# A change to a kernel

A Trainium2 kernel in raw Bass. Each change is traced through the code before it is run; then its result is given, and at the end why.

## The inputs

The reference program's inputs, by name, type and shape:

~~~text
L0_attn_hidden_states: float32 [2, 2048, 128]
L0_attn_rel_pos: float32 [1]
L0_attn_Wq: float32 [128, 128]
L0_attn_Wk: float32 [128, 128]
L0_attn_Wv: float32 [128, 128]
L0_attn_Wo: float32 [128, 128]
L0_ffn_Wg: float32 [128, 8]
L0_ffn_W1: float32 [8, 128, 256]
L0_ffn_W2: float32 [8, 256, 128]
~~~

## The kernel

This version passes the check below. Parts that the changes do not touch are left out, as marked.

~~~python
from contextlib import ExitStack
import concourse.bass as bass
from concourse import mybir
F32 = mybir.dt.float32
F32R = mybir.dt.float32r
U32 = mybir.dt.uint32
ALU = mybir.AluOpType
ACT = mybir.ActivationFunctionType
AX_X = mybir.AxisListType.X
P = 128
HEADS = 8
DH = P // HEADS
CHUNK = 64
PAIRS = HEADS // 2
PW = 2 * DH
TILE = 512
GROUPS = TILE // P
CHUNKS = TILE // CHUNK
TILES = 8
BATCHES = 2
PER_BATCH = TILES // BATCHES
EXPERTS = 8
TOP = 2
HIDDEN = 256
HALVES = HIDDEN // P
LN_EPS = 1e-5
TOP_EPS = 1e-8
PARTS = 4
PER_PART = EXPERTS // PARTS
# ... lines 30 to 39 stand in the diff
C_EVEN = C_DK + P
# ... lines 41 to 45 left out
def place(s):
    return (s % BATCHES) * PER_BATCH + s // BATCHES
def buffers(s):
# ... lines 49 to 55 stand in the diff
    with ExitStack() as ctx:
        def sb(name, shape, dt=F32):
            return ctx.enter_context(nc.sbuf_tensor(name, shape, dt))
        def sem(name):
            return ctx.enter_context(nc.semaphore(name))
# ... lines 61 to 78 stand in the diff
        scale = sb("scale", [P, 2, EXPERTS, TILE])
        act_place = act_sf[:].rearrange("p a r h t -> p (a r h t)")
        scale_place = scale[:, 0].rearrange("p e t -> p (e t)")
        taken = {"act": 0, "scale": 0}
        def two(name, width, where):
# ... lines 84 to 91 stand in the diff
        k_d = [b.rearrange("p (g d) -> p g d", d=P) for b in two("k_d", TILE, "scale")]
        v_flat = two("v_z", GROUPS * PAIRS * 4 * DH, "scale")
        v_z = [b.rearrange("p (n h d) -> p n h d", h=4, d=DH) for b in v_flat]
# ... lines 95 to 113 stand in the diff
        root = sb("root", [P, GROUPS, TOP])
# ... lines 115 to 118 left out
        w1_in = late[:, 0:EXPERTS * HIDDEN].rearrange("p (e h) -> p e h", h=HIDDEN)
        w2_in = late[:, EXPERTS * HIDDEN:2 * EXPERTS * HIDDEN].rearrange("p (n d) -> p n d", d=P)
# ... lines 121 to 124 left out
        h_ps = ctx.enter_context(nc.psum_tensor("h_ps", [P, 2, HALVES, TILE], F32))
        y_ps = ctx.enter_context(nc.psum_tensor("y_ps", [P, TILE], F32))
        bank = [ctx.enter_context(nc.psum_tensor(f"bank{i}", [P, TILE], F32)) for i in range(3)]
        b0 = (bank[0][:], h_ps[:, 0, 0])
        b1 = (bank[1][:], h_ps[:, 0, 1])
        b2 = (bank[2][:], h_ps[:, 1, 0])
        out_bank = (bank[1][:], h_ps[:, 1, 0])
# ... lines 132 to 164 stand in the diff
            sem("combine_ready"), sem("root_t_done"), sem("root_t_ready"), sem("root_stored"))
        scale_loaded = [[sem(f"scale_loaded{i}{j}") for j in range(PARTS)] for i in range(2)]
        h_done, act_s_ready, act_hi_ready, act_f_ready = (
            sem("h_done"), sem("act_s_ready"), sem("act_hi_ready"), sem("act_f_ready"))
        pool_low_ready, dve_low_ready = sem("pool_low_ready"), sem("dve_low_ready")
# ... lines 170 to 188 stand in the diff
            return HALVES * (u + 1) - dve_lows(u)
        block = ctx.enter_context(nc.Block())
        @block.sync
        def _(sp):
            def load(s):
# ... lines 194 to 199 stand in the diff
                    for j in range(PARTS):
                        sp.wait_ge(scale_loaded[s % 2][j], DMA * (s // 2))
                sp.dma_start(scratch[s % 2].rearrange("(r p) -> r p", p=P), combine_t[:]).then_inc(root_stored, DMA)
                sp.wait_ge(root_stored, DMA * (s + 1))
# ... lines 204 to 210 stand in the diff
                        sp.wait_ge(act_s_ready, EXPERTS * (s - 2) + PER_PART * (j + 1))
                    part = slice(j * row // PARTS, (j + 1) * row // PARTS)
                    sp.dma_start(scale[:, s % 2].rearrange("p e n -> p (e n)")[:, part],
                                 scratch[s % 2, part].partition_broadcast(P)).then_inc(scale_loaded[s % 2][j], DMA)
# ... lines 215 to 226 stand in the diff
                if f >= 1:
# ... lines 228 to 233 stand in the diff
            sp.wait_ge(out_stored, DMA * TILES)
        @block.tensor
        def _(pe):
            def keep_warm(n):
                for _ in range(n):
                    pe.matmul(y_ps[:, 0:P], zeros[:], zeros[:], start=True, stop=True)
# ... lines 240 to 246 stand in the diff
                elif u == 1:
                    pe.wait_ge(x2_ready, 2)
                    pe.wait_ge(x_hi_ready, 2)
                    pe.wait_ge(x_lo_ready, 2)
                else:
                    if e == 0:
                        pe.wait_ge(x_hi_ready, f + 1)
                        pe.wait_ge(x_lo_ready, f + 1)
                    pe.wait_ge(act_s_ready, u - 1)
# ... lines 256 to 264 stand in the diff
                if u == 0:
                    pe.wait_ge(w2_high, 1)
# ... lines 267 to 277 left out
                for n in range(HALVES):
# ... lines 279 to 307 stand in the diff
                last.then_inc(kt_done, 1)
            def scores(s, pairs):
# ... lines 310 to 316 left out
                for g in range(GROUPS):
                    for c in range(2):
                        for pair in pairs:
                            rows = slice(PW * pair, PW * (pair + 1))
                            last = pe.matmul(score_bank(s, pair)[CHUNK * c:CHUNK * (c + 1), P * g:P * (g + 1)],
# ... lines 322 to 324 left out
            def state_updates(s):
                b = buffers(s)
# ... lines 327 to 333 stand in the diff
                            rows = slice(CHUNK * c, CHUNK * (c + 1))
                            cols = slice(PW * pair, PW * (pair + 1))
                            last = pe.matmul(chunk_bank(s, c)[cols, PW * g:PW * (g + 1)], k_d[b][rows, g, cols],
# ... lines 337 to 351 left out
            def outputs_before(s):
                b = buffers(s)
                pe.wait_ge(state_ready, s + 1)
                for g in range(GROUPS):
                    for c in range(2):
                        for pair in range(PAIRS):
                            rows = slice(PW * pair, PW * (pair + 1))
                            last = pe.matmul(chunk_bank(s, c)[rows, CHUNK * g:CHUNK * (g + 1)],
                                             state[rows, s % 2, :, 2 * g + c], chunk_of(q_d[b][rows], 2 * g + c),
                                             start=False, stop=(g == GROUPS - 1), skip_group_check=True)
                last.then_inc(av_done, 1)
            def project_out(s):
                b = buffers(s)
                pe.wait_ge(o_t_ready, s + 1)
                if s >= 3:
                    pe.wait_ge(root_t_ready, s)
# ... lines 368 to 400 stand in the diff
                    pe.wait_ge(out_ready, s - 2)
                pe.transpose(root_bank[buffers(s)][0:EXPERTS * GROUPS, 0:P], combine_r[:].rearrange("p e g -> p (e g)"),
                             ident).then_inc(root_t_done, 1)
            def transpose_y(f):
# ... lines 405 to 412 left out
                for g in range(GROUPS):
                    last = pe.transpose(b1[0][:, P * g:P * (g + 1)], y_t[:, g], ident)
                last.then_inc(yt_done, 1)
# ... lines 416 to 423 stand in the diff
                        project_v(a)
# ... lines 425 to 436 left out
                if p < TILES:
# ... lines 438 to 444 stand in the diff
                        transpose_roots(p)
# ... lines 446 to 489 stand in the diff
                    if EXPERTS * f + e >= 2:
# ... lines 491 to 497 left out
            transpose_y(TILES - 1)
# ... lines 499 to 528 stand in the diff
                if before(s):
                    dve.wait_ge(av_done, before(s))
                nc.vector.tensor_tensor(
                    q_d[b].rearrange("p (c i) -> p c i", i=CHUNK), b2[b].rearrange("p (c i) -> p c i", i=CHUNK),
                    cst[:, C_DQ:C_DQ + CHUNK].unsqueeze(1).to_broadcast([P, CHUNKS, CHUNK]), ALU.mult
                ).then_inc(q_d_ready, 1)
            def decay_k(s):
                b = buffers(s)
                dve.wait_ge(kt_done, s + 1)
                if before(s):
                    dve.wait_ge(u_done, before(s))
                nc.vector.tensor_tensor(
                    k_d[b], b0[b].rearrange("p (g d) -> p g d", d=P),
                    cst[:, C_DK:C_DK + P].unsqueeze(1).to_broadcast([P, GROUPS, P]), ALU.mult
                ).then_inc(k_d_ready, 1)
# ... lines 544 to 565 left out
            def scan_states(s):
                r = s % 2
                dve.wait_ge(update_ready, 2 * (s + 1))
                if s >= 2:
                    dve.wait_ge(av_done, s - 1)
                nc.vector.tensor_tensor_scan(state[:, r].rearrange("p e c -> p (e c)"),
                                             cst[:, C_SDECAY:C_SDECAY + PW * (CHUNKS + 1)],
# ... lines 573 to 595 stand in the diff
                dve.wait_ge(expd_ready, s + 1)
                for g in range(GROUPS):
                    last = nc.vector.max(best[:, g], expd[:, g])
# ... lines 599 to 613 left out
                nc.vector.tensor_tensor(
                    chosen[:].rearrange("p g k e -> p (g k) e"), iota,
# ... lines 616 to 623 stand in the diff
                dve.wait_ge(root_ready, s + 1)
                dve.wait_ge(choose_step, CHOOSE_STEPS * (s + 1))
# ... lines 626 to 654 left out
            def add_experts(f):
# ... lines 656 to 658 left out
                nc.vector.tensor_tensor(out_sb[:], b1[0].rearrange("p (g d) -> p g d", d=P), x_all[:, f % X_RING],
                                        ALU.add).then_inc(out_ready, 1)
            nc.vector.memset(zeros[:], 0.0).then_inc(zeroed, 1)
# ... lines 662 to 700 stand in the diff
            for f in range(TILES):
# ... lines 702 to 745 left out
            low(UNITS - 1)
# ... lines 747 to 771 stand in the diff
                if before(s):
# ... lines 773 to 775 left out
            def copy_k(s):
                act.wait_ge(k_done, s + 1)
                nc.scalar.copy(k_t[buffers(s)], b0[buffers(s)]).then_inc(k_t_ready, 1)
# ... lines 779 to 789 stand in the diff
                if before(s):
                    act.wait_ge(wo_done, before(s))
                for c in range(2):
                    last = nc.scalar.copy(o_t[b][:, :, c],
                                          chunk_bank(s, c)[:, 0:TILE // 2].rearrange("p (g i) -> p g i", i=CHUNK))
# ... lines 795 to 803 stand in the diff
                    act.wait_ge(choose_step, CHOOSE_STEPS * s)
                nc.scalar.activation(expd[:], logits[:], ACT.Exp).then_inc(expd_ready, 1)
            def copy_roots(s):
                act.wait_ge(root_t_done, s + 1)
                if s >= 1:
                    act.wait_ge(root_stored, DMA * s)
                nc.scalar.copy(combine_t[:], root_bank[buffers(s)][0:EXPERTS * GROUPS, 0:P]).then_inc(root_t_ready, 1)
# ... lines 811 to 824 left out
            def copy_y(f):
                act.wait_ge(y_done, EXPERTS * (f + 1))
                if f >= 1:
                    act.wait_ge(yt_done, f)
# ... lines 829 to 874 stand in the diff
                    copy_k(a)
# ... lines 876 to 883 stand in the diff
# ... lines 884 to 887 left out
# ... lines 888 to 895 stand in the diff
                    copy_o(a)
                square(u + 7)
            copy_y(TILES - 1)
# ... lines 899 to 926 stand in the diff
# ... lines 927 to 933 left out
# ... lines 934 to 946 stand in the diff
                a, p, u = f + AHEAD + 1, f + AHEAD, EXPERTS * f
# ... lines 948 to 963 left out
def constant_table():
    import numpy as np
# ... lines 966 to 971 stand in the diff
    t[:, C_DECAY:C_DECAY + HEADS * CHUNK] = np.tile(decay.transpose(1, 0, 2).reshape(CHUNK, -1), (2, 1))
# ... lines 973 to 982 left out
def kernel(**inputs):
# ... lines 984 to 987 left out
# ... lines 988 to 993 stand in the diff
    out = nc.dram_tensor("out", arrays["x"].shape, F32, kind="ExternalOutput").ap()
    build(nc, scratch=scratch, out=out, **args)
    result = run_bass_kernel_spmd(nc, [arrays], core_ids=[0])
    return result.results[0]["out"]
~~~

## The check

Each version is built for the chip and then run in the instruction-level simulator with its race detector on. The run must end, and the outputs must be finite and agree with the reference within bounds. A version can fail by a data race, a semaphore race, a deadlock, NaN or inf, wrong values, a read of memory that it has not written, or a refusal by the build. The simulator fills memory that was never written with NaN and refuses most reads of bytes that still belong to an earlier tile. The race detector takes semaphore waits and drains, with what follows from them, as order. Queue order serves between TensorE's matmuls and transposes, except in the row-tile case below; on another engine it does not order a compute instruction's write after an earlier compute instruction's read, whatever the distance. It also counts as data races, when nothing orders them, two engines on one PSUM bank and 32-partition quadrant, reads included; two matmuls from different row tiles of one tiling mode into one bank and quadrant; and two Pool instructions in which different Q7 cores both read or both write the same 16 partitions, the cores being counted from each operand's start partition. A wait on an engine's compute instruction covers its earlier compute instructions. Most reads of SBUF or PSUM bytes last written under another tensor's name are refused, padding included.

## Change 1, to the kernel above

~~~diff
--- before.py
+++ after.py
@@ -30,10 +30,13 @@
 DMA = 16
 AHEAD = 2
 X_RING = 6
-XN2_RING = 3
+XT_RING = 3
+X2T_RING = 3
+STAT_RING = 4
 LAG = 3
 SHARED_FROM = 5
-C_IDENT = 0
+C_CENTER = 0
+C_IDENT = C_CENTER + P
 C_DECAY = C_IDENT + P
 C_DQ = C_DECAY + HEADS * CHUNK
 C_DK = C_DQ + CHUNK
@@ -49,7 +52,7 @@
     return 1 if s == 1 else 0
 def before(s):
     return 0 if s < 2 else 1 if s == 2 else s
-def build(nc, x, wq, wk, wv, wo, wg, w1, w2, constants, scratch, out):
+def build(nc, x, x_tr, wq, wk, wv, wo, wg, w1, w2, constants, scratch, out):
     x_t = x.rearrange("b (t g p) d -> (b t) p g d", g=GROUPS, p=P)
     out_t = out.rearrange("b (t g p) d -> (b t) p g d", g=GROUPS, p=P)
     row = EXPERTS * TILE
@@ -61,18 +64,19 @@
         cst = sb("cst", [P, C_ALL])
         w_attn = sb("w_attn", [P, 4, P])
         wg_in = sb("wg_in", [P, EXPERTS])
-        wg_hi, wg_lo = (sb(n, [P, EXPERTS], F32R) for n in ("wg_hi", "wg_lo"))
+        w_center = sb("w_center", [P, 3, P])
+        wg_parts = sb("wg_parts", [P, 2, EXPERTS], F32R)
         w1_hi, w1_lo = (sb(n, [P, EXPERTS, HIDDEN], F32R) for n in ("w1_hi", "w1_lo"))
         w2_hi, w2_lo = (sb(n, [P, EXPERTS * HALVES, P], F32R) for n in ("w2_hi", "w2_lo"))
         x_all = sb("x_all", [P, X_RING, GROUPS, P])
+        x_t_in = sb("x_t_in", [P, XT_RING, TILE])
         minus_half = sb("minus_half", [P, GROUPS])
         half = sb("half", [P, GROUPS * TOP])
-        stats = sb("stats", [P, 2, 2, GROUPS, 6])
-        moments = sb("moments", [P, 2, 2, GROUPS, 2])
-        variance = sb("variance", [P, 2, 2, GROUPS])
-        minus_mean = sb("minus_mean", [P, 2, 2, GROUPS])
-        rstd = sb("rstd", [P, 2, 2, GROUPS])
-        shift = sb("shift", [P, 2, 2, GROUPS])
+        stats = sb("stats", [P, 2, STAT_RING, GROUPS, 6])
+        moments = sb("moments", [P, 2, STAT_RING, GROUPS, 2])
+        variance = sb("variance", [P, 2, STAT_RING, GROUPS])
+        rstd = sb("rstd", [P, 2, STAT_RING, GROUPS])
+        precision = sb("precision", [P, STAT_RING, GROUPS])
         act_hi, act_lo = (sb(n, [P, 4, HALVES, TILE], F32R) for n in ("act_hi", "act_lo"))
         act_sf = sb("act_sf", [P, 2, 2, HALVES, TILE])
         act_s, act_f = act_sf[:, 0], act_sf[:, 1]
@@ -84,8 +88,6 @@
             at = taken[where]
             taken[where] = at + width
             return sb(name, [P, width])[:], (act_place if where == "act" else scale_place)[:, at:at + width]
-        xn1 = [b.rearrange("p (g d) -> p g d", d=P) for b in two("xn1", TILE, "scale")]
-        xn1_t = two("xn1_t", TILE, "scale")
         q_m = [b.rearrange("p (n t) -> p n t", n=2) for b in two("q_m", 2 * TILE, "scale")]
         q_d = two("q_d", TILE, "act")
         k_t = two("k_t", TILE, "scale")
@@ -95,19 +97,20 @@
         attn = [b.rearrange("p (n g j i) -> p n g j i", n=PAIRS, j=2, i=CHUNK)
                 for b in two("attn", HEADS * GROUPS * CHUNK, "act")]
         o_t = [b.rearrange("p (g c i) -> p g c i", c=2, i=CHUNK) for b in two("o_t", TILE, "act")]
-        xn2 = [b.rearrange("p (g d) -> p g d", d=P) for b in two("xn2", TILE, "act")]
         update = sb("update", [P, BATCHES, PW, CHUNKS + 1])
         state = sb("state", [P, BATCHES, PW, CHUNKS + 1])
-        x_hi = sb("x_hi", [P, XN2_RING, TILE], F32R)
-        x_lo = sb("x_lo", [P, XN2_RING, TILE], F32R)
+        x_hi = sb("x_hi", [P, X2T_RING, TILE], F32R)
+        x_lo = sb("x_lo", [P, X2T_RING, TILE], F32R)
         top = sb("top", [P, GROUPS])
+        logit_sum = sb("logit_sum", [P, GROUPS, EXPERTS])
+        shifted = sb("shifted", [P, GROUPS, EXPERTS])
         logits = sb("logits", [P, GROUPS, EXPERTS])
         expd = sb("expd", [P, GROUPS, EXPERTS])
         total = sb("total", [P, GROUPS])
         best = sb("best", [P, GROUPS, 8])
         best_at = sb("best_at", [P, GROUPS, 8], U32)
         best_f = sb("best_f", [P, GROUPS, TOP])
-        denom = sb("denom", [P, 2, GROUPS])
+        denom = sb("denom", [P, 3, GROUPS])
         r_denom = sb("r_denom", [P, GROUPS])
         chosen = sb("chosen", [P, GROUPS, TOP, EXPERTS])
         share = sb("share", [P, GROUPS, TOP])
@@ -132,33 +135,34 @@
         t2_bank = (bank[2][:], h_ps[:, 1, 1])
         route_bank = (bank[2][:], y_ps[:])
         root_bank = (bank[1][:], y_ps[:])
+        center_bank = (y_ps[:], h_ps[:, 1, 1])
         def score_bank(s, pair):
             return (b0, b1)[pair % 2][buffers(s)]
         def chunk_bank(s, c):
             return (b2, b0)[c][buffers(s)]
         ident = cst[:, C_IDENT:C_IDENT + P]
         first_loaded = sem("first_loaded")
+        center_loaded, w_center_done, w_center_ready = sem("center_loaded"), sem("w_center_done"), sem("w_center_ready")
         w1_loaded, w2_loaded, wg_loaded = sem("w1_loaded"), sem("w2_loaded"), sem("wg_loaded")
-        w1_high, wg_high, w2_high = sem("w1_high"), sem("wg_high"), sem("w2_high")
-        w1_low, wg_low, w2_low = sem("w1_low"), sem("wg_low"), sem("w2_low")
+        piece_done, piece_high, piece_low = sem("piece_done"), sem("piece_high"), sem("piece_low")
+        w2_high, w2_low = sem("w2_high"), sem("w2_low")
         zeroed, exponents_set, spare_zeroed = sem("zeroed"), sem("exponents_set"), sem("spare_zeroed")
         x_loaded = [sem(f"x_loaded{i}") for i in range(X_RING)]
+        x_t_loaded = [sem(f"x_t_loaded{i}") for i in range(XT_RING)]
         norm_step = [sem(f"norm_step{i}") for i in range(2)]
         variance_ready = [sem(f"variance_ready{i}") for i in range(2)]
         rstd_ready = [sem(f"rstd_ready{i}") for i in range(2)]
-        shift_ready = [sem(f"shift_ready{i}") for i in range(2)]
-        xn1_ready, xn1_second = sem("xn1_ready"), sem("xn1_second")
-        t1_done, xn1_t_ready = sem("t1_done"), sem("xn1_t_ready")
+        precision_ready = sem("precision_ready")
         q_done, k_done, v_done, kt_done = sem("q_done"), sem("k_done"), sem("v_done"), sem("kt_done")
         q_m_ready, q_d_ready, k_t_ready = sem("q_m_ready"), sem("q_d_ready"), sem("k_t_ready")
         k_d_ready, v_z_ready = sem("k_d_ready"), sem("v_z_ready")
         qk_done, attn_ready = sem("qk_done"), sem("attn_ready")
         u_done, update_ready, state_ready = sem("u_done"), sem("update_ready"), sem("state_ready")
         av_done, o_t_ready, wo_done, x2_ready = sem("av_done"), sem("o_t_ready"), sem("wo_done"), sem("x2_ready")
-        xn2_ready, t2_done, x_hi_ready, x_lo_ready = (
-            sem("xn2_ready"), sem("t2_done"), sem("x_hi_ready"), sem("x_lo_ready"))
-        router_done, top_ready, logits_ready, expd_ready = (
-            sem("router_done"), sem("top_ready"), sem("logits_ready"), sem("expd_ready"))
+        t2_done, x_hi_ready, x_lo_ready = sem("t2_done"), sem("x_hi_ready"), sem("x_lo_ready")
+        router_done, logit_sum_ready, top_ready, shifted_ready, logits_ready, expd_ready = (
+            sem("router_done"), sem("logit_sum_ready"), sem("top_ready"), sem("shifted_ready"), sem("logits_ready"),
+            sem("expd_ready"))
         choose_step, share_ready, root_ready, spread_ready = (
             sem("choose_step"), sem("share_ready"), sem("root_ready"), sem("spread_ready"))
         combine_ready, root_t_done, root_t_ready, root_stored = (
@@ -170,19 +174,13 @@
         y_done = sem("y_done")
         y_t_ready, yt_done, out_ready, out_stored = sem("y_t_ready"), sem("yt_done"), sem("out_ready"), sem("out_stored")
         NORM_STEPS = 2
-        CHOOSE_STEPS = 8
+        CHOOSE_STEPS = 9
+        PIECES = 1 + EXPERTS // 2
         UNITS = TILES * EXPERTS
         def chunk_of(ap, c):
             return ap[..., CHUNK * c:CHUNK * (c + 1)]
         def by_expert(ap):
             return ap.unsqueeze(2).to_broadcast([P, GROUPS, EXPERTS])
-        def wait_xn(eng, which, s):
-            if which == 1:
-                eng.wait_ge(xn2_ready, s + 1)
-            elif s == 1:
-                eng.wait_ge(xn1_second, 1)
-            else:
-                eng.wait_ge(xn1_ready, max(s, 1))
         def dve_lows(u):
             return max(0, u + 1 - SHARED_FROM * EXPERTS)
         def pool_lows(u):
@@ -194,6 +192,10 @@
                 if s >= X_RING:
                     sp.wait_ge(out_ready, s - X_RING + 1)
                 sp.dma_start(x_all[:, s % X_RING], x_t[place(s)]).then_inc(x_loaded[s % X_RING], DMA)
+            def load_transposed(s):
+                if s >= XT_RING:
+                    sp.wait_ge(v_done, s - XT_RING + 1)
+                sp.dma_start(x_t_in[:, s % XT_RING], x_tr[place(s)]).then_inc(x_t_loaded[s % XT_RING], DMA)
             def scales(s):
                 sp.wait_ge(root_t_ready, s + 1)
                 if s >= 2:
@@ -204,7 +206,7 @@
                 if s == 0:
                     sp.wait_ge(av_done, 2)
                 elif s == 1:
-                    sp.wait_ge(w1_low, 4)
+                    sp.wait_ge(piece_done, PIECES)
                     sp.wait_ge(w2_low, 4)
                 for j in range(PARTS):
                     if s >= 2:
@@ -215,12 +217,20 @@
             def store(s):
                 sp.wait_ge(out_ready, s + 1)
                 sp.dma_start(out_t[place(s)], out_sb[:]).then_inc(out_stored, DMA)
+            sp.dma_start(cst[:, C_CENTER:C_CENTER + P], constants[:, C_CENTER:C_CENTER + P]).then_inc(center_loaded, DMA)
+            for n, w in enumerate((wq, wk, wv)):
+                sp.dma_start(w_attn[:, n], w).then_inc(center_loaded, DMA)
+            load_transposed(0)
             load(0)
-            sp.dma_start(cst[:], constants).then_inc(first_loaded, DMA)
-            for n, w in enumerate((wq, wk, wv, wo)):
-                sp.dma_start(w_attn[:, n], w).then_inc(first_loaded, DMA)
-            for s in range(1, AHEAD + 3):
+            sp.dma_start(cst[:, C_IDENT:], constants[:, C_IDENT:]).then_inc(first_loaded, DMA)
+            load_transposed(1)
+            load(1)
+            sp.dma_start(w_attn[:, 3], wo).then_inc(first_loaded, DMA)
+            load_transposed(2)
+            for s in range(2, AHEAD + 3):
                 load(s)
+            for s in range(XT_RING, AHEAD + 3):
+                load_transposed(s)
             scales(0)
             scales(1)
             for f in range(TILES):
@@ -228,6 +238,7 @@
                     store(f - 1)
                 if f + AHEAD + 3 < TILES:
                     load(f + AHEAD + 3)
+                    load_transposed(f + AHEAD + 3)
                 if f + AHEAD < TILES:
                     scales(f + AHEAD)
             store(TILES - 1)
@@ -240,7 +251,7 @@
             def w1_product(f, e):
                 u = EXPERTS * f + e
                 if u == 0:
-                    pe.wait_ge(w1_low, 4)
+                    pe.wait_ge(piece_low, PIECES)
                     pe.wait_ge(x_hi_ready, 1)
                     pe.wait_ge(x_lo_ready, 1)
                     pe.wait_ge(o_t_ready, 2)
@@ -256,9 +267,9 @@
                 for n in range(HALVES):
                     cols = slice(n * P, (n + 1) * P)
                     h = h_ps[:, u % 2, n]
-                    pe.matmul(h, w1_lo[:, e, cols], x_hi[:, f % XN2_RING], start=True, stop=False)
-                    pe.matmul(h, w1_hi[:, e, cols], x_lo[:, f % XN2_RING], start=False, stop=False)
-                    last = pe.matmul(h, w1_hi[:, e, cols], x_hi[:, f % XN2_RING], start=False, stop=True)
+                    pe.matmul(h, w1_lo[:, e, cols], x_hi[:, f % X2T_RING], start=True, stop=False)
+                    pe.matmul(h, w1_hi[:, e, cols], x_lo[:, f % X2T_RING], start=False, stop=False)
+                    last = pe.matmul(h, w1_hi[:, e, cols], x_hi[:, f % X2T_RING], start=False, stop=True)
                 last.then_inc(h_done, 1)
             def w2_product(u):
                 f, e, r = u // EXPERTS, u % EXPERTS, u % 4
@@ -279,29 +290,43 @@
                     last = pe.matmul(y_ps[:], w2_hi[:, HALVES * e + n], act_lo[:, r, n], start=False,
                                      stop=(e == EXPERTS - 1 and n == HALVES - 1))
                 last.then_inc(y_done, 1)
-            def transpose_xn1(s):
-                b = buffers(s)
-                wait_xn(pe, 0, s)
+            def center_attention():
+                pe.wait_ge(center_loaded, 4 * DMA)
+                pe.matmul(b1[0][:, 0:3 * P], cst[:, C_CENTER:C_CENTER + P], w_attn[:, 0:3].rearrange("p n d -> p (n d)"),
+                          start=True, stop=True).then_inc(w_center_done, 1)
+            def center_piece(i):
+                if i == 0:
+                    pe.wait_ge(wg_loaded, DMA)
+                elif i == 1:
+                    pe.wait_ge(w1_loaded, DMA)
+                if i >= 2:
+                    pe.wait_ge(piece_low, i - 1)
+                whole = wg_in[:] if i == 0 else w1_in[:, 2 * i - 2:2 * i].rearrange("p e h -> p (e h)")
+                pe.matmul(center_bank[i % 2][:, 0:whole.shape[1]], cst[:, C_CENTER:C_CENTER + P], whole,
+                          start=True, stop=True).then_inc(piece_done, 1)
+            def project_qk(s):
+                b = buffers(s)
+                if s == 0:
+                    pe.wait_ge(w_center_ready, 1)
+                pe.wait_ge(x_t_loaded[s % XT_RING], DMA * (s // XT_RING + 1))
                 if before(s):
                     pe.wait_ge(o_t_ready, before(s))
-                for g in range(GROUPS):
-                    last = pe.transpose(b0[b][:, P * g:P * (g + 1)], xn1[b][:, g], ident)
-                last.then_inc(t1_done, 1)
-            def project_qk(s):
-                b = buffers(s)
-                pe.wait_ge(xn1_t_ready, s + 1)
-                pe.matmul(b2[b], w_attn[:, 0], xn1_t[b], start=True, stop=True).then_inc(q_done, 1)
-                pe.matmul(b0[b], w_attn[:, 1], xn1_t[b], start=True, stop=True).then_inc(k_done, 1)
+                if s == 2:
+                    pe.wait_ge(logit_sum_ready, 1)
+                pe.matmul(b2[b], w_center[:, 0], x_t_in[:, s % XT_RING], start=True, stop=True).then_inc(q_done, 1)
+                pe.matmul(b0[b], w_center[:, 1], x_t_in[:, s % XT_RING], start=True, stop=True).then_inc(k_done, 1)
             def project_v(s):
                 b = buffers(s)
                 if before(s):
                     pe.wait_ge(x2_ready, before(s))
                 for g in range(GROUPS):
-                    last = pe.matmul(b1[b][:, P * g:P * (g + 1)], xn1_t[b][:, P * g:P * (g + 1)], w_attn[:, 2],
-                                     start=True, stop=True)
+                    last = pe.matmul(b1[b][:, P * g:P * (g + 1)], x_t_in[:, s % XT_RING, P * g:P * (g + 1)],
+                                     w_center[:, 2], start=True, stop=True)
                 last.then_inc(v_done, 1)
             def transpose_k(s):
                 b = buffers(s)
+                if s == 0:
+                    pe.wait_ge(first_loaded, 2 * DMA)
                 pe.wait_ge(k_t_ready, s + 1)
                 for g in range(GROUPS):
                     last = pe.transpose(b0[b][:, P * g:P * (g + 1)], k_t[b][:, P * g:P * (g + 1)], ident)
@@ -327,7 +352,7 @@
                 pe.wait_ge(q_d_ready, s + 1)
                 pe.wait_ge(attn_ready, PAIRS * s + 3)
                 if before(s):
-                    pe.wait_ge(logits_ready, before(s))
+                    pe.wait_ge(logit_sum_ready, before(s))
                 for g in range(GROUPS):
                     for pair in range(PAIRS):
                         for c in range(2):
@@ -368,33 +393,36 @@
                 for g in range(GROUPS):
                     last = pe.matmul(out_bank[b][:, P * g:P * (g + 1)], o_t[b][:, g], w_attn[:, 3], start=True, stop=True)
                 last.then_inc(wo_done, 1)
-            def transpose_xn2(s):
-                b = buffers(s)
-                pe.wait_ge(xn2_ready, s + 1)
-                if s != 1:
-                    pe.wait_ge(q_d_ready, min(max(s + 2, 3), TILES))
-                for g in range(GROUPS):
-                    last = pe.transpose(t2_bank[b][:, P * g:P * (g + 1)], xn2[b][:, g], ident)
+            def transpose_x2(s):
+                b = buffers(s)
+                pe.wait_ge(x2_ready, s + 1)
+                if s == 1:
+                    pe.wait_ge(piece_low, 4)
+                elif 2 <= s < TILES - 1:
+                    pe.wait_ge(q_d_ready, s + 2)
+                for g in range(GROUPS):
+                    last = pe.transpose(t2_bank[b][:, P * g:P * (g + 1)], x_all[:, s % X_RING, g], ident)
                 last.then_inc(t2_done, 1)
             def route(s):
-                r = s % XN2_RING
+                r = s % X2T_RING
                 pe.wait_ge(x_hi_ready, s + 1)
                 pe.wait_ge(x_lo_ready, s + 1)
                 if s == 0:
-                    pe.wait_ge(wg_low, 1)
-                for g in range(GROUPS):
-                    o = route_bank[buffers(s)][:, EXPERTS * g:EXPERTS * (g + 1)]
-                    hi, lo = x_hi[:, r, P * g:P * (g + 1)], x_lo[:, r, P * g:P * (g + 1)]
-                    pe.matmul(o, lo, wg_hi[:], start=True, stop=False)
-                    pe.matmul(o, hi, wg_lo[:], start=False, stop=False)
-                    last = pe.matmul(o, hi, wg_hi[:], start=False, stop=True)
+                    pe.wait_ge(piece_low, 1)
+                elif s == 1:
+                    pe.wait_ge(piece_low, PIECES)
+                parts = wg_parts[:].rearrange("p n e -> p (n e)")
+                for g in range(GROUPS):
+                    o = route_bank[buffers(s)][:, 2 * EXPERTS * g:2 * EXPERTS * (g + 1)]
+                    pe.matmul(o, x_lo[:, r, P * g:P * (g + 1)], parts, start=True, stop=False)
+                    last = pe.matmul(o, x_hi[:, r, P * g:P * (g + 1)], parts, start=False, stop=True)
                 last.then_inc(router_done, 1)
             def transpose_roots(s):
                 pe.wait_ge(combine_ready, s + 1)
                 if s == 0:
                     pe.wait_ge(attn_ready, PAIRS * 3)
                 elif s == 1:
-                    pe.wait_ge(logits_ready, 2)
+                    pe.wait_ge(logit_sum_ready, 2)
                 elif s == 2:
                     pe.wait_ge(attn_ready, PAIRS * 4)
                 else:
@@ -416,8 +444,6 @@
             def slot(f, n):
                 a, p = f + AHEAD + 1, f + AHEAD
                 if a < TILES:
-                    if n == 0:
-                        transpose_xn1(a)
                     if n == 2:
                         project_qk(a)
                     if n == 3:
@@ -438,7 +464,7 @@
                     if n == 1:
                         project_out(p)
                     if n == 5:
-                        transpose_xn2(p)
+                        transpose_x2(p)
                     if n == 7:
                         route(p)
                     if n == 15:
@@ -446,44 +472,46 @@
                 if f >= 1 and n == 10:
                     transpose_y(f - 1)
             pe.wait_ge(zeroed, 1)
-            keep_warm(24)
-            pe.wait_ge(first_loaded, 5 * DMA)
-            transpose_xn1(0)
+            keep_warm(8)
+            center_attention()
             project_qk(0)
-            transpose_xn1(1)
             project_v(0)
             transpose_k(0)
             project_qk(1)
             scores(0, (0, 1))
+            transpose_k(1)
             project_v(1)
-            transpose_k(1)
             scores(0, (2, 3))
+            center_piece(0)
             scores(1, (0, 1))
             state_updates(0)
+            center_piece(1)
+            outputs_within(0)
+            outputs_before(0)
+            center_piece(2)
+            project_out(0)
             scores(1, (2, 3))
-            outputs_within(0)
+            transpose_x2(0)
+            center_piece(3)
             state_updates(1)
-            outputs_before(0)
+            route(0)
+            project_qk(2)
             outputs_within(1)
-            project_out(0)
-            transpose_xn1(2)
             outputs_before(1)
-            project_qk(2)
+            center_piece(4)
+            project_v(2)
             project_out(1)
-            project_v(2)
             transpose_k(2)
-            transpose_xn2(0)
+            transpose_x2(1)
             scores(2, (0, 1))
-            route(0)
-            transpose_xn2(1)
-            scores(2, (2, 3))
+            transpose_roots(0)
             w1_product(0, 0)
             route(1)
+            w1_product(0, 1)
+            scores(2, (2, 3))
             state_updates(2)
-            w1_product(0, 1)
-            transpose_roots(0)
+            transpose_roots(1)
             outputs_within(2)
-            transpose_roots(1)
             outputs_before(2)
             for f in range(TILES):
                 for e in range(EXPERTS):
@@ -499,30 +527,36 @@
         @block.vector
         def _(dve):
             def statistics(s, which):
-                b, xs = s % 2, x_all[:, s % X_RING]
+                r, xs = s % STAT_RING, x_all[:, s % X_RING]
                 if which == 0:
                     dve.wait_ge(x_loaded[s % X_RING], DMA * (s // X_RING + 1))
-                if s >= 2:
-                    dve.wait_ge(shift_ready[which], s - 1)
-                for g in range(GROUPS):
-                    last = nc.vector.bn_stats(stats[:, which, b, g], xs[:, g])
+                for g in range(GROUPS):
+                    last = nc.vector.bn_stats(stats[:, which, r, g], xs[:, g])
                 last.then_inc(norm_step[which], 1)
                 dve.wait_ge(norm_step[which], NORM_STEPS * s + 1)
-                if s >= 2:
-                    wait_xn(dve, which, s - 2)
-                for g in range(GROUPS):
-                    last = nc.vector.bn_aggr(moments[:, which, b, g], stats[:, which, b, g])
+                for g in range(GROUPS):
+                    last = nc.vector.bn_aggr(moments[:, which, r, g], stats[:, which, r, g])
                 last.then_inc(norm_step[which], 1)
                 dve.wait_ge(norm_step[which], NORM_STEPS * s + 2)
-                nc.vector.tensor_scalar(minus_mean[:, which, b], moments[:, which, b, :, 0], -1.0, None, ALU.mult)
-                nc.vector.tensor_scalar(variance[:, which, b], moments[:, which, b, :, 1], LN_EPS, None, ALU.add
+                if s >= STAT_RING:
+                    dve.wait_ge(rstd_ready[which], s - STAT_RING + 1)
+                nc.vector.tensor_scalar(variance[:, which, r], moments[:, which, r, :, 1], LN_EPS, None, ALU.add
                                         ).then_inc(variance_ready[which], 1)
-            def normalise_second():
-                dve.wait_ge(rstd_ready[0], 2)
-                for g in range(GROUPS):
-                    last = nc.vector.tensor_scalar(xn1[1][:, g], x_all[:, 1, g], moments[:, 0, 1, g, 0:1],
-                                                   rstd[:, 0, 1, g:g + 1], ALU.subtract, ALU.mult)
-                last.then_inc(xn1_second, 1)
+                if which == 0:
+                    dve.wait_ge(variance_ready[0], s + 1)
+                    if s >= STAT_RING:
+                        dve.wait_ge(v_z_ready, s - STAT_RING + 1)
+                    nc.vector.reciprocal(precision[:, r], variance[:, 0, r]).then_inc(precision_ready, 1)
+            def copy_centered():
+                dve.wait_ge(w_center_done, 1)
+                nc.vector.tensor_copy(w_center[:].rearrange("p n d -> p (n d)"), b1[0][:, 0:3 * P]
+                                      ).then_inc(w_center_ready, 1)
+            def low_piece(i):
+                hi, lo = ((wg_parts[:, 0], wg_parts[:, 1]) if i == 0 else
+                          (w[:, 2 * i - 2:2 * i].rearrange("p e h -> p (e h)") for w in (w1_hi, w1_lo)))
+                dve.wait_ge(piece_high, i + 1)
+                nc.vector.tensor_tensor(lo, center_bank[i % 2][:, 0:lo.shape[1]], hi.bitcast(F32), ALU.subtract
+                                        ).then_inc(piece_low, 1)
             def decay_q(s):
                 b = buffers(s)
                 dve.wait_ge(q_m_ready, s + 1)
@@ -573,23 +607,34 @@
                                              update[:, r].rearrange("p e c -> p (e c)"), 0.0, ALU.mult, ALU.add
                                              ).then_inc(state_ready, 1)
             def add_attention(s):
+                r, xs = s % STAT_RING, x_all[:, s % X_RING]
                 dve.wait_ge(wo_done, s + 1)
-                nc.vector.tensor_tensor(x_all[:, s % X_RING], out_bank[buffers(s)].rearrange("p (g d) -> p g d", d=P),
-                                        x_all[:, s % X_RING], ALU.add).then_inc(x2_ready, 1)
+                dve.wait_ge(rstd_ready[0], s + 1)
+                for g in range(GROUPS):
+                    last = nc.vector.scalar_tensor_tensor(
+                        out=xs[:, g], in0=out_bank[buffers(s)][:, P * g:P * (g + 1)], scalar=rstd[:, 0, r, g:g + 1],
+                        in1=xs[:, g], op0=ALU.mult, op1=ALU.add)
+                last.then_inc(x2_ready, 1)
                 dve.wait_ge(x2_ready, s + 1)
             def low_x(s):
-                r = s % XN2_RING
+                r = s % X2T_RING
                 dve.wait_ge(x_hi_ready, s + 1)
                 nc.vector.tensor_tensor(x_lo[:, r], t2_bank[buffers(s)], x_hi[:, r].bitcast(F32), ALU.subtract
                                         ).then_inc(x_lo_ready, 1)
             def shift_logits(s):
                 dve.wait_ge(router_done, s + 1)
-                l_ps = route_bank[buffers(s)][:, 0:GROUPS * EXPERTS].rearrange("p (g e) -> p g e", e=EXPERTS)
-                nc.vector.tensor_reduce(top[:], l_ps, AX_X, ALU.max).then_inc(top_ready, 1)
+                l_ps = route_bank[buffers(s)][:, 0:2 * GROUPS * EXPERTS].rearrange("p (g n e) -> p g e n", n=2, e=EXPERTS)
+                nc.vector.tensor_reduce(logit_sum[:], l_ps, AX_X, ALU.add).then_inc(logit_sum_ready, 1)
+                dve.wait_ge(logit_sum_ready, s + 1)
+                nc.vector.tensor_reduce(top[:], logit_sum[:], AX_X, ALU.max).then_inc(top_ready, 1)
                 dve.wait_ge(top_ready, s + 1)
+                nc.vector.tensor_tensor(shifted[:], logit_sum[:], by_expert(top[:]), ALU.subtract).then_inc(shifted_ready, 1)
+                dve.wait_ge(shifted_ready, s + 1)
+                dve.wait_ge(rstd_ready[1], s + 1)
                 if s >= 1:
                     dve.wait_ge(expd_ready, s)
-                nc.vector.tensor_tensor(logits[:], l_ps, by_expert(top[:]), ALU.subtract).then_inc(logits_ready, 1)
+                nc.vector.tensor_tensor(logits[:], shifted[:], by_expert(rstd[:, 1, s % STAT_RING]), ALU.mult
+                                        ).then_inc(logits_ready, 1)
             def choose(s):
                 def chosen_step(n):
                     dve.wait_ge(choose_step, CHOOSE_STEPS * s + n)
@@ -616,8 +661,11 @@
                     best_f[:].rearrange("p g k -> p (g k)").unsqueeze(2).to_broadcast([P, GROUPS * TOP, EXPERTS]),
                     ALU.is_equal).then_inc(choose_step, 1)
                 chosen_step(6)
-                nc.vector.reciprocal(r_denom[:], denom[:, 1]).then_inc(choose_step, 1)
+                nc.vector.tensor_tensor(denom[:, 2], denom[:, 1], variance[:, 1, s % STAT_RING], ALU.mult
+                                        ).then_inc(choose_step, 1)
                 chosen_step(8)
+                nc.vector.reciprocal(r_denom[:], denom[:, 2]).then_inc(choose_step, 1)
+                chosen_step(9)
                 nc.vector.tensor_tensor(share[:], best[:, :, 0:TOP], r_denom[:].unsqueeze(2).to_broadcast([P, GROUPS, TOP]),
                                         ALU.mult).then_inc(share_ready, 1)
             def spread_roots(s):
@@ -662,39 +710,44 @@
             nc.vector.memset(v_flat[0], 0.0).then_inc(zeroed, 1)
             nc.vector.memset(update[:], 0.0).then_inc(zeroed, 1)
             dve.wait_ge(zeroed, 3)
+            copy_centered()
             statistics(0, 0)
             statistics(1, 0)
-            dve.wait_ge(first_loaded, 5 * DMA)
-            normalise_second()
+            dve.wait_ge(first_loaded, 2 * DMA)
             decay_q(0)
             decay_k(0)
-            statistics(2, 0)
             decay_q(1)
             decay_scores(0, (0, 1))
             decay_k(1)
             decay_scores(0, (2, 3))
-            decay_scores(1, (0, 1))
+            low_piece(0)
             mask_updates(0)
             scan_states(0)
-            decay_scores(1, (2, 3))
-            mask_updates(1)
-            scan_states(1)
+            decay_scores(1, (0, 1))
+            low_piece(1)
+            low_piece(2)
             add_attention(0)
             statistics(0, 1)
+            decay_scores(1, (2, 3))
+            low_x(0)
+            low_piece(3)
+            mask_updates(1)
+            shift_logits(0)
+            scan_states(1)
+            choose(0)
+            decay_q(2)
+            low_piece(4)
+            spread_roots(0)
             add_attention(1)
-            decay_q(2)
+            decay_k(2)
+            low_x(1)
             statistics(1, 1)
-            decay_k(2)
-            low_x(0)
             decay_scores(2, (0, 1))
-            shift_logits(0)
-            low_x(1)
-            choose(0)
+            statistics(2, 0)
+            shift_logits(1)
             decay_scores(2, (2, 3))
-            shift_logits(1)
-            spread_roots(0)
+            choose(1)
             mask_updates(2)
-            choose(1)
             scan_states(2)
             statistics(3, 0)
             spread_roots(1)
@@ -747,25 +800,13 @@
             add_experts(TILES - 1)
         @block.scalar
         def _(act):
-            def high_weights(loaded, hi, whole, done):
-                act.wait_ge(loaded, DMA)
-                nc.scalar.copy(hi[:], whole).then_inc(done, 1)
-            def normalise(s, which):
-                b, ready = s % 2, (xn1_ready, xn2_ready)[which]
-                target = (xn1, xn2)[which][buffers(s)]
-                act.wait_ge(shift_ready[which], s + 1)
-                if before(s):
-                    act.wait_ge((t1_done, t2_done)[which], before(s))
-                for g in range(GROUPS):
-                    last = nc.scalar.activation(target[:, g], x_all[:, s % X_RING, g], ACT.Identity,
-                                                bias=shift[:, which, b, g:g + 1], scale=rstd[:, which, b, g:g + 1])
-                last.then_inc(ready, 1)
-            def copy_xn1(s):
-                b = buffers(s)
-                act.wait_ge(t1_done, s + 1)
-                if before(s):
-                    act.wait_ge(v_done, before(s))
-                nc.scalar.copy(xn1_t[b], b0[b]).then_inc(xn1_t_ready, 1)
+            def high_piece(i):
+                act.wait_ge(piece_done, i + 1)
+                hi = wg_parts[:, 0] if i == 0 else w1_hi[:, 2 * i - 2:2 * i].rearrange("p e h -> p (e h)")
+                nc.scalar.copy(hi, center_bank[i % 2][:, 0:hi.shape[1]]).then_inc(piece_high, 1)
+            def high_second():
+                act.wait_ge(w2_loaded, DMA)
+                nc.scalar.copy(w2_hi[:], w2_in).then_inc(w2_high, 1)
             def mask_q(s):
                 b = buffers(s)
                 act.wait_ge(q_done, s + 1)
@@ -779,11 +820,16 @@
             def copy_v(s):
                 b = buffers(s)
                 act.wait_ge(v_done, s + 1)
+                act.wait_ge(precision_ready, s + 1)
                 if s == 1:
                     act.wait_ge(spare_zeroed, 1)
                 if before(s):
                     act.wait_ge(av_done, before(s))
-                nc.scalar.copy(v_z[b][:, :, ::3], b1[b].rearrange("p (n h d) -> p n h d", h=2, d=DH)).then_inc(v_z_ready, 1)
+                for g in range(GROUPS):
+                    last = nc.scalar.activation(v_z[b][:, PAIRS * g:PAIRS * (g + 1), ::3],
+                                                b1[b][:, P * g:P * (g + 1)].rearrange("p (n h d) -> p n h d", h=2, d=DH),
+                                                ACT.Copy, scale=precision[:, s % STAT_RING, g:g + 1])
+                last.then_inc(v_z_ready, 1)
             def copy_o(s):
                 b = buffers(s)
                 act.wait_ge(av_done, s + 1)
@@ -795,9 +841,9 @@
                 last.then_inc(o_t_ready, 1)
             def high_x(s):
                 act.wait_ge(t2_done, s + 1)
-                if s >= XN2_RING:
-                    act.wait_ge(h_done, EXPERTS * (s - XN2_RING + 1))
-                nc.scalar.copy(x_hi[:, s % XN2_RING], t2_bank[buffers(s)]).then_inc(x_hi_ready, 1)
+                if s >= X2T_RING:
+                    act.wait_ge(h_done, EXPERTS * (s - X2T_RING + 1))
+                nc.scalar.copy(x_hi[:, s % X2T_RING], t2_bank[buffers(s)]).then_inc(x_hi_ready, 1)
             def exponentiate(s):
                 act.wait_ge(logits_ready, s + 1)
                 if s >= 1:
@@ -829,46 +875,40 @@
                 nc.scalar.copy(y_t[:].rearrange("p g n -> p (g n)"), y_ps[:]).then_inc(y_t_ready, 1)
             act.wait_ge(zeroed, 1)
             nc.scalar.activation(table_load[:], zeros[:, 0:1], ACT.Exp)
-            act.wait_ge(first_loaded, 5 * DMA)
+            act.wait_ge(center_loaded, 4 * DMA)
             act.dma_start(wg_in[:], wg).then_inc(wg_loaded, DMA)
             act.dma_start(w1_in, w1.rearrange("e d h -> d e h")).then_inc(w1_loaded, DMA)
             act.dma_start(w2_in, w2.rearrange("e (n h) d -> h (e n) d", h=P)).then_inc(w2_loaded, DMA)
             act.wait_ge(zeroed, 3)
-            normalise(0, 0)
-            copy_xn1(0)
+            act.wait_ge(first_loaded, 2 * DMA)
             mask_q(0)
             copy_k(0)
-            copy_xn1(1)
             copy_v(0)
             mask_q(1)
             copy_k(1)
             copy_v(1)
-            high_weights(w1_loaded, w1_hi, w1_in, w1_high)
-            normalise(2, 0)
-            high_weights(wg_loaded, wg_hi, wg_in[:], wg_high)
+            high_piece(0)
+            high_second()
+            high_piece(1)
             copy_o(0)
-            copy_xn1(2)
-            copy_o(1)
-            high_weights(w2_loaded, w2_hi, w2_in, w2_high)
+            high_piece(2)
+            high_x(0)
+            high_piece(3)
             mask_q(2)
             copy_k(2)
-            normalise(0, 1)
+            exponentiate(0)
+            copy_o(1)
+            high_piece(4)
             copy_v(2)
-            high_x(0)
-            normalise(1, 1)
+            copy_roots(0)
             high_x(1)
-            exponentiate(0)
             exponentiate(1)
-            copy_roots(0)
+            copy_roots(1)
             copy_o(2)
-            copy_roots(1)
-            normalise(3, 0)
             for f in range(TILES):
                 a, p, u = f + AHEAD + 1, f + AHEAD, EXPERTS * f
                 if 1 <= f and p - 1 < TILES:
                     copy_roots(p - 1)
-                if a < TILES:
-                    copy_xn1(a)
                 square(u)
                 if a < TILES:
                     mask_q(a)
@@ -876,8 +916,6 @@
                 square(u + 1)
                 if a < TILES:
                     copy_v(a)
-                if p < TILES:
-                    normalise(p, 1)
                 square_high(u + 2)
                 if f >= 1:
                     copy_y(f - 1)
@@ -888,8 +926,6 @@
                 square(u + 4)
                 if p < TILES:
                     exponentiate(p)
-                if a + 1 < TILES:
-                    normalise(a + 1, 0)
                 square(u + 5)
                 square(u + 6)
                 if a < TILES:
@@ -899,28 +935,24 @@
         @block.gpsimd
         def _(pool):
             def root_variance(s, which):
-                b = s % 2
+                r = s % STAT_RING
                 pool.wait_ge(variance_ready[which], s + 1)
-                if s >= 2:
-                    wait_xn(pool, which, s - 2)
-                nc.gpsimd.tensor_tensor(rstd[:, which, b], variance[:, which, b], minus_half[:], ALU.pow
+                if s >= STAT_RING:
+                    pool.wait_ge((x2_ready, logits_ready)[which], s - STAT_RING + 1)
+                nc.gpsimd.tensor_tensor(rstd[:, which, r], variance[:, which, r], minus_half[:], ALU.pow
                                         ).then_inc(rstd_ready[which], 1)
-                pool.wait_ge(rstd_ready[which], s + 1)
-                nc.gpsimd.tensor_tensor(shift[:, which, b], minus_mean[:, which, b], rstd[:, which, b], ALU.mult
-                                        ).then_inc(shift_ready[which], 1)
             def root_shares(s):
                 pool.wait_ge(share_ready, s + 1)
                 if s >= 1:
                     pool.wait_ge(combine_ready, s)
                 nc.gpsimd.tensor_tensor(root[:].rearrange("p g n -> p (g n)"), share[:].rearrange("p g n -> p (g n)"),
                                         half[:], ALU.pow).then_inc(root_ready, 1)
-            def low_weights(high, hi, whole, lo, done, n):
-                pool.wait_ge(high, 1)
-                rows = whole.shape[1] // n
-                for i in range(n):
-                    part = slice(rows * i, rows * (i + 1))
-                    nc.gpsimd.tensor_tensor(lo[:, part], whole[:, part], hi[:, part].bitcast(F32), ALU.subtract
-                                            ).then_inc(done, 1)
+            def low_second():
+                pool.wait_ge(w2_high, 1)
+                for i in range(4):
+                    part = slice(4 * i, 4 * (i + 1))
+                    nc.gpsimd.tensor_tensor(w2_lo[:, part], w2_in[:, part], w2_hi[:, part].bitcast(F32), ALU.subtract
+                                            ).then_inc(w2_low, 1)
             def low(u):
                 pool.wait_ge(act_f_ready, u + 1)
                 if u >= 4:
@@ -934,13 +966,11 @@
             pool.wait_ge(exponents_set, 2)
             root_variance(0, 0)
             root_variance(1, 0)
+            low_second()
+            root_variance(0, 1)
+            root_shares(0)
+            root_variance(1, 1)
             root_variance(2, 0)
-            low_weights(w1_high, w1_hi, w1_in, w1_lo, w1_low, 4)
-            low_weights(wg_high, wg_hi, wg_in, wg_lo, wg_low, 1)
-            root_variance(0, 1)
-            root_variance(1, 1)
-            low_weights(w2_high, w2_hi, w2_in, w2_lo, w2_low, 4)
-            root_shares(0)
             root_shares(1)
             root_variance(3, 0)
             for f in range(TILES):
@@ -966,6 +996,7 @@
     gamma = 1.0 - np.exp2(-5.0 - np.arange(HEADS))
     i = np.arange(CHUNK)
     t = np.zeros((P, C_ALL), np.float64)
+    t[:, C_CENTER:C_CENTER + P] = np.eye(P) - 1.0 / P
     t[:, C_IDENT:C_IDENT + P] = np.eye(P)
     diff = i[None, :] - i[:, None]
     decay = np.where(diff >= 0, gamma[:, None, None] ** np.maximum(diff, 0), 0.0) * DH ** -0.5
@@ -988,6 +1019,7 @@
     names = {"x": "L0_attn_hidden_states", "wq": "L0_attn_Wq", "wk": "L0_attn_Wk", "wv": "L0_attn_Wv",
              "wo": "L0_attn_Wo", "wg": "L0_ffn_Wg", "w1": "L0_ffn_W1", "w2": "L0_ffn_W2"}
     arrays = {k: np.ascontiguousarray(inputs[n]) for k, n in names.items()}
+    arrays["x_tr"] = np.ascontiguousarray(arrays["x"].reshape(TILES, TILE, P).transpose(0, 2, 1))
     arrays["constants"] = constant_table()
     args = {k: nc.dram_tensor(k, a.shape, F32, kind="ExternalInput").ap() for k, a in arrays.items()}
     scratch = nc.dram_tensor("scratch", (2, EXPERTS * TILE), F32, kind="Internal").ap()
~~~

### Trace

1. The hunks, in order.
- Constants: `XT_RING` 3, `X2T_RING` 3, `STAT_RING` 4, `C_CENTER` placed before `C_IDENT`; new input `x_tr`.
- SBUF: adds `w_center`, `wg_parts`, `x_t_in`, `precision`, `logit_sum`, `shifted`; statistics rings of 4; drops `xn1`, `xn1_t`, `xn2`, `shift`.
- `center_bank = (y_ps, h_ps[:,1,1])`; semaphores `center_*`, `w_center_*`, `piece_*`, `x_t_loaded`, `precision_ready`, `logit_sum_ready`, `shifted_ready`; `CHOOSE_STEPS` 9, `PIECES` 5.
- SP: `load_transposed`, first loads split over two semaphores, `scales(1)` waits `piece_done`.
- PE: `center_attention`, `center_piece`, projections from `x_t_in`, `transpose_x2`, `route` with 16 columns per group, new prologue order.
- DVE: `statistics` with a reciprocal, `copy_centered`, `low_piece`, scaled `add_attention`, longer `shift_logits` and `choose`, new order.
- ACT: `high_piece`, `high_second`, scaled `copy_v`, new order.
- Pool: `root_variance` without shift, `low_second`, new order.
- Host: centering matrix, `x_tr`.

2. First loads. `center_loaded` gets four DMAs (matrix, wq, wk, wv) and is waited at `4 * DMA` = 64. `first_loaded` gets two (rest of `cst`, wo) and is waited at 32 by DVE, ACT and `transpose_k(0)`, the first PE user of `ident`. Both waits are full counts.

3. The `x_t_in` ring. Slot 0 takes tiles 0, 3, 6. `load_transposed(3)` waits `v_done >= 1`, tile 6 waits 4, tile 7 (slot 1) waits 5. `project_v(s-3)` is the slot's last reader, and the wait covers the earlier q and k matmuls. `project_qk(6)` waits `x_t_loaded[0] >= 48`, the third load. Only one load per semaphore is in flight at a time.

4. Space and operands. Added per partition: `x_t_in` 6144 B, `w_center` 1536 B, `cst` 512 B. Removed: three 2048 B tiles. Growth is small, so no sum is formed. Centering matmuls write 384, 8 and 512 fp32 columns, each within a bank. `low_piece` and `add_attention` each take one PSUM tensor input; the Trainium skill, PSUM — Partial Sum Buffer, allows VectorE at most one. The Pool instructions printed touch SBUF only. `copy_v` gives `ACT.Copy` a `[P,1]` scale; whether the builder treats Copy specially there, the Trainium skill does not say.

5. Does the centering collide in PSUM? `center_attention` writes bank[1], `copy_centered` reads it after `w_center_done`, and `project_qk(0)` waits `w_center_ready` ahead of `project_v(0)`. Pieces 0, 2, 4 use `y_ps`, pieces 1, 3 use `h_ps[:,1,1]`. Piece 2 waits `piece_low >= 1`, piece 3 waits 2, piece 4 waits 3: the bank's previous piece each time. `low_piece(i)` waits `piece_high >= i+1`, so ACT and DVE never read a bank together. `transpose_x2(1)` waits 4 for `h_ps[:,1,1]`; `route(1)` and `w1_product(0,0)` wait 5. These lines close it.

6. bank[2] for tile 0. `transpose_x2(0)` follows `project_out(0)`, which waited `o_t_ready >= 1` for `copy_o(0)`. `route(0)` waits for `x_hi_ready` and `x_lo_ready`. `shift_logits(0)` reads the bank once, and `project_qk(2)` has `pe.wait_ge(logit_sum_ready, 1)`. In the loop, `transpose_x2(2)` waits `q_d_ready >= 4`, which is `decay_q(3)`; tile 7 needs no such wait, having `project_out(7)` ahead of it. Ordered.

7. Statistics rings. The removed `shift_ready` and `wait_xn` waits guarded two-slot rings. Now `variance` at s = 4 waits `rstd_ready >= 1`, `precision` waits `v_z_ready >= 1`, `rstd` waits `x2_ready` or `logits_ready >= 1`; at s = 7 each waits 4. DVE's own earlier reads of `moments` and `variance` are covered by `dve.wait_ge(norm_step...)` on a later DVE instruction. `choose` gains one increment and the constant moves from 8 to 9, which agrees.

8. `precision_ready`: can each wait be met? It rises once per `statistics(s, 0)`. `copy_v(s)` has `act.wait_ge(precision_ready, s + 1)`. For s = 0 and 1 the producers open the DVE stream. For s = 2 the value 3 comes from `statistics(2, 0)`, which the change moved late. The DVE order is:
`add_attention(1)`, `decay_k(2)`, `low_x(1)`, `statistics(1, 1)`, `decay_scores(2, (0, 1))`, `statistics(2, 0)`.
`low_x(1)` opens with `dve.wait_ge(x_hi_ready, s + 1)`, value 2. Only `high_x` increments `x_hi_ready`. The ACT order is:
`high_x(0)`, ..., `high_piece(4)`, `copy_v(2)`, `copy_roots(0)`, `high_x(1)`.
The Trainium skill, PSUM — Partial Sum Buffer, states that the ScalarE and VectorE queues are strict FIFO. ACT stops in `copy_v(2)` with `precision_ready` = 2, and `high_x(1)` lies behind it, leaving `x_hi_ready` = 1. DVE stops in `low_x(1)`, and `statistics(2, 0)` lies behind that. Each needs the other, and every line of the cycle is printed.

9. Do both engines reach those points? PE: `center_piece(2)` needs `low_piece(0)`, early on DVE. `project_out(0)` needs `copy_o(0)`, behind `high_piece(1)`, whose matmul precedes `outputs_within(0)`. `low_piece(2)` needs `high_piece(2)`, right after `copy_o(0)`. `route(0)` needs `low_x(0)`, then `shift_logits(0)` needs `rstd_ready[1] >= 1` from Pool after `low_second`, which needs `high_second`, early on ACT. `exponentiate(0)` precedes `copy_o(1)` and `high_piece(4)`, and `choose(0)` precedes `low_piece(4)`. `add_attention(1)` needs `project_out(1)`, `decay_k(2)` needs `transpose_k(2)`, issued in that order. No printed wait blocks earlier; the bodies of `scores`, `decay_scores`, `mask_updates` and `outputs_within` are left out.

10. `transpose_roots(0)` keeps `pe.wait_ge(attn_ready, PAIRS * 3)` = 12. The wait `PAIRS * s + 3` in `state_updates` fits one increment per pair, so 12 means all four pairs of tile 2. The new PE order issues `scores(2, (2, 3))` after `transpose_roots(0)`, whereas the old order had it before. `decay_scores(2, (2, 3))` reads those scores; its waits are left out. Independently of them, it stands behind `low_x(1)` on DVE, so `attn_ready` stays at 8 and PE stops here at the latest. `copy_roots(0)`, also ahead of `high_x(1)`, waits `root_t_done >= 1` from this transpose: a second printed cycle through `low_x(1)`.

11. Remaining places. `h_ps[:,0,1]` is read by `decay_scores(1, (2, 3))`, ahead of `low_piece(4)`, so `piece_low >= 5` covers it. `wg_parts`, `w1_hi` and `w1_lo` are written under their own names by `high_piece` and `low_piece` before the `piece_low` waits of their readers. `scales(1)` waits `piece_done >= 5` and `w2_low >= 4` for the readers of `w1_in` and `w2_in`; the layout of `late` is left out. The algebra of the folded normalisation never reaches an output, since the stream stops before the first `store`.

12. Weighing. Steps 2 to 7 show no unordered access among the printed lines before the stop. A refusal of the scaled Copy is possible but unsupported by any printed rule. The cycle between `copy_v(2)` and `low_x(1)` holds on every schedule, and the cycle through `transpose_roots(0)` stands behind it. The forecast is a deadlock in the prologue, with ACT at `precision_ready` 2 of 3 and DVE at `x_hi_ready` 1 of 2.

Verdict before the run: it deadlocks (chance of passing: 2 in 100).

### Result

The version deadlocked.

~~~text
DeadlockException: Deadlock detected!
simulate(): machine quiescent with 52 timeline(s) still parked — deadlock:
  core 0 I-3108: parked on SemWait { wait: SyncWait { sync_type: semaphore, id: 150, ant_name: Some("x_hi_ready"), wait_mode: sem_ge_imm, wait_value: Some(2), wait_reg: None }, receive_overhead_ns: 7 }
  core 0 I-4130: parked on SemWait { wait: SyncWait { sync_type: semaphore, id: 130, ant_name: Some("precision_ready"), wait_mode: sem_ge_imm, wait_value: Some(3), wait_reg: None }, receive_overhead_ns: 4 }
  core 0 I-4666: parked on SemWait { wait: SyncWait { sync_type: semaphore, id: 127, ant_name: Some("variance_ready1"), wait_mode: sem_ge_imm, wait_value: Some(2), wait_reg: None }, receive_overhead_ns: 35 }
[cut]
~~~

## Trying a fix

Step 8 names the cycle: `x_hi_ready` 2 is DVE in `low_x(1)`, `precision_ready` 3 is ACT in `copy_v(2)`. `variance_ready1` 2 is Pool in `root_variance(1, 1)`, starved by DVE. Step 10's cycle needs `copy_roots(0)` behind `high_x(1)` and `transpose_roots(0)` behind tile 2's scores.

~~~diff
--- before.py
+++ after.py
@@ -505,9 +505,9 @@
             transpose_x2(1)
             scores(2, (0, 1))
-            transpose_roots(0)
             w1_product(0, 0)
             route(1)
             w1_product(0, 1)
             scores(2, (2, 3))
+            transpose_roots(0)
             state_updates(2)
             transpose_roots(1)
@@ -739,4 +739,5 @@
             low_piece(4)
             spread_roots(0)
+            statistics(2, 0)
             add_attention(1)
             decay_k(2)
@@ -744,5 +745,4 @@
             statistics(1, 1)
             decay_scores(2, (0, 1))
-            statistics(2, 0)
             shift_logits(1)
             decay_scores(2, (2, 3))
@@ -901,7 +901,7 @@
             high_piece(4)
             copy_v(2)
-            copy_roots(0)
             high_x(1)
             exponentiate(1)
+            copy_roots(0)
             copy_roots(1)
             copy_o(2)
~~~

`statistics(2, 0)` now precedes `low_x(1)`, so `copy_v(2)` can pass and `high_x(1)` follows. `transpose_roots(0)` issues after both score groups of tile 2, and `copy_roots(0)` no longer holds `high_x(1)` back; it still precedes `copy_o(2)`, which guards bank[1] for `project_out(2)`. No count or space changes. The left-out waits of `scores` and the loop, and races or wrong values that the deadlock hid, remain the risk; a pass is likely. Chance of passing: 77 in 100.

The patched version passed the check.

The run confirms that both cycles are gone and that nothing they hid fails the check; the patched version was not run on a chip. The patch cures the fault: only order changes, no wait is dropped. It gives up the early place of `transpose_roots(0)` and `copy_roots(0)`. No hunk ran alone, so the need for each is not proven. By the printed waits `statistics(2, 0)` could also stand directly before `low_x(1)`.

## Why change 1 failed

The rule: a wait holds back everything after it on its engine; the ScalarE and VectorE queues are strict FIFO, as cited in step 8. A count must therefore not come from work queued behind something that needs, directly or through other engines, what is queued behind the wait. Before the change `copy_v` had no `precision_ready` wait, and `statistics(2, 0)` stood right after `decay_k(0)`, far ahead of `low_x(1)`.

The second cycle obeys the same rule on PE. Before the change `scores(2, (2, 3))` preceded `transpose_roots(0)`, and `high_x(1)` preceded `copy_roots(0)`, which made the same `attn_ready` wait safe. That the wait for 12 needs `decay_scores(2, (2, 3))` is inferred, since that body is left out. If so, the order of `transpose_roots(0)` and `scores(2, (2, 3))` on PE is enough to block, and moving `copy_roots(0)` alone would not free it. A version with only the first cycle cut is not run.

A chip would hang too (not run): the Trainium skill, Debugging Trainium Hangs, lists unsatisfiable semaphore waits as a cause of hangs.

The trace in hindsight. Step 8 decided it, and it holds: the run parked where it said. Step 10 holds in naming a second printed cycle, though no run shows that cycle alone. Its count of 8 inferred one increment per pair from `PAIRS * s + 3`; the patched version keeps the wait for 12 and passes, so that count is reached once the order allows it. Step 9 rested on left-out bodies; the message confirms that ACT reached `copy_v(2)`. The doubt in step 4 on the scaled `ACT.Copy` is settled: the build accepted it, and the patched version passed with it. Step 4 was wrong to call the skill silent there: its page on the ScalarE activation tables names an operand handling for Copy in the compiler back end.

To carry over. When a change adds a cross-engine wait and reorders hand-written prologues, find the call that supplies the needed count for each tile and check that nothing ahead of it on its queue waits, directly or through another engine, on work queued behind the new wait. Recheck unchanged waits whose producers were moved later.
